# A change to a kernel

A Trainium2 kernel in raw Bass. Each change is traced through the code before it is run; then its result is given, and at the end why.

## The inputs

From the reference program:

~~~python
kernel_name = 'mk_conv_seq_d1_conv_nchw256_22ac59'
~~~

The reference program's inputs, by name, type and shape:

~~~text
x: float32 [8, 256, 56, 56]
L0_conv_xq_w: float32 [512, 128]
L0_conv_xq_b: float32 [512]
L0_conv_xk_w: float32 [512, 128]
L0_conv_xk_b: float32 [512]
L0_conv_xv_w: float32 [512, 128]
L0_conv_xv_b: float32 [512]
L0_conv_xp_w: float32 [128, 512]
L0_conv_xp_b: float32 [128]
L0_conv_rel_x: float32 [4, 3136]
L0_conv_yq_w: float32 [512, 128]
L0_conv_yq_b: float32 [512]
L0_conv_yk_w: float32 [512, 128]
L0_conv_yk_b: float32 [512]
L0_conv_yv_w: float32 [512, 128]
L0_conv_yv_b: float32 [512]
L0_conv_yp_w: float32 [128, 512]
L0_conv_yp_b: float32 [128]
L0_conv_rel_y: float32 [4, 3136]
L0_conv_cp_w: float32 [256, 256]
L0_conv_cp_b: float32 [256]
L0_conv_m1_w: float32 [512, 256]
L0_conv_m1_b: float32 [512]
L0_conv_m2_w: float32 [256, 512]
L0_conv_m2_b: float32 [256]
L0_conv_ls1: float32 [256, 1, 1]
L0_conv_ls2: float32 [256, 1, 1]
~~~

## The kernel

This version passes the check below. Parts that the changes do not touch are left out, as marked.

~~~python
from contextlib import ExitStack
import concourse.bass as bass
from concourse import mybir
F32 = mybir.dt.float32
F32R = mybir.dt.float32r
ALU = mybir.AluOpType
ACT = mybir.ActivationFunctionType
AX_X = mybir.AxisListType.X
P = 128
B, DIM, L = 8, 256, 56
HW = L * L
NH = 4
HALF = DIM // 2
HD = DIM // 2
SCALE = float(HD) ** -0.5
T = DIM // P
FT = 2 * DIM // P
SEQ = 4
BLK = 2 * SEQ * L
STEPS_IMG = L // (2 * SEQ)
STEPS = B * STEPS_IMG
LQ = L // NH
PAD = 64
QW = 2 * SEQ * L
NCOL = 30
C_QB, C_VB, C_PB, C_CPB, C_M1B, C_M2B, C_LS1, C_LS2 = 0, 8, 16, 18, 20, 24, 26, 28
def axial_block_kernel(nc, x, wq, wk, wv, wpT, cpT, m1T, m2T, columns, ls_rows, rel_tiled, out):
    ctx = ExitStack()
    with ctx:
        def sb(name, shape, dt=F32):
            return ctx.enter_context(nc.sbuf_tensor(name, shape, dt))
        def bank(name):
            return ctx.enter_context(nc.psum_tensor(name, [P, 512], F32))
        def sem(name):
            return ctx.enter_context(nc.semaphore(name))
        ident = sb("ident", [P, P])
        cols = sb("cols", [P, NCOL])
# ... lines 38 to 44 left out
        cp_w = sb("cp_w", [P, T, DIM])
        m1_hi = sb("m1_hi", [P, T, 2 * DIM], F32R)
        m1_lo = sb("m1_lo", [P, T, 2 * DIM], F32R)
        m2_w = sb("m2_w", [P, FT, DIM])
        m2_hi = sb("m2_hi", [P, FT, DIM], F32R)
        m2_lo = sb("m2_lo", [P, FT, DIM], F32R)
        cp_bias = sb("cp_bias", [P, T])
        m2_bias = sb("m2_bias", [P, T])
# ... lines 53 to 67 left out
        ax = sb("ax", [P, HW])
        ay = sb("ay", [P, 2 * HW])
        x_tail = sb("x_tail", [P, T, BLK])
        cp_in = sb("cp_in", [P, T, BLK])
        net = sb("net", [P, T, BLK])
        net_hi = sb("net_hi", [P, T, BLK], F32R)
        net_lo = sb("net_lo", [P, T, BLK], F32R)
        hid = sb("hid", [P, FT, BLK])
        hid_hi = sb("hid_hi", [P, FT, BLK], F32R)
        hid_lo = sb("hid_lo", [P, FT, BLK], F32R)
# ... lines 78 to 87 left out
        ps_mlp = [bank("ps_mlp0"), bank("ps_mlp1")]
# ... lines 89 to 93 left out
        ident_made = sem("ident_made")
# ... lines 95 to 99 left out
        tail_loaded = sem("tail_loaded")
        stored = sem("stored")
# ... lines 102 to 122 left out
        o_out = sem("o_out")
        cpin_made = sem("cpin_made")
        cp_done = sem("cp_done")
        net_made = sem("net_made")
        nethi_made = sem("nethi_made")
        netlo_made = sem("netlo_made")
        m1_done = sem("m1_done")
        hid_made = sem("hid_made")
        hidhi_made = sem("hidhi_made")
        hidlo_made = sem("hidlo_made")
        m2_done = sem("m2_done")
        out_made = sem("out_made")
        x_v = x
        out_v = out
        def chunk_of(ap, c, t0, nt):
            src = ap[bass.ds(c // STEPS_IMG, 1), t0 * P:(t0 + nt) * P, bass.ds((c % STEPS_IMG) * BLK, BLK)]
            return src.rearrange("b (t p) n -> p (b t) n", p=P)
        def y_block(buf, s):
            v = buf[:, :].rearrange("p (a h w) -> p a w h", a=2, h=L)
            img, q = s // STEPS_IMG, s % STEPS_IMG
            return v[:, bass.ds(img % 2, 1), bass.ds(q * 2 * SEQ, 2 * SEQ), :].rearrange("p a w h -> p (a w) h")
        block = ctx.enter_context(nc.Block())
        @block.sync
        def _(sp):
            for b in range(T):
                for w, src in enumerate((wq, wk, wv, wpT)):
                    sp.dma_start(stage[:, b, w], src[b].rearrange("(h d) c -> d h c", d=P)).then_inc(weights_in, 16)
            sp.dma_start(st_cp, cpT.rearrange("(t p) o -> p t o", p=P)).then_inc(weights_in, 16)
            sp.dma_start(st_m1, m1T.rearrange("(t p) o -> p t o", p=P)).then_inc(weights_in, 16)
            sp.dma_start(st_m2, m2T.rearrange("(t p) o -> p t o", p=P)).then_inc(weights_in, 16)
            for q in range(STEPS_IMG):
                sp.dma_start(y_image[:, q * BLK:(q + 1) * BLK], chunk_of(x_v, q, 1, 1)[:, 0, :]).then_inc(y_loaded, 16)
            sp.dma_start(x_raw[:, :], chunk_of(x_v, 0, 0, 1)[:, 0, :]).then_inc(x_loaded, 16)
            def load_y(s):
                sp.wait_ge(xpad_made, 2 * s + 2)
                sp.wait_ge(xlo_made, 2 * s + 2)
                n = s + STEPS_IMG
                at = (n // STEPS_IMG) % 2 * HW + n % STEPS_IMG * BLK
                sp.dma_start(y_image[:, bass.ds(at, BLK)], chunk_of(x_v, n, 1, 1)[:, 0, :]).then_inc(y_loaded, 16)
            def load_x(s):
                sp.wait_ge(xpad_made, 2 * s - 1)
                sp.wait_ge(xlo_made, 2 * s - 1)
                sp.dma_start(x_raw[:, :], chunk_of(x_v, s, 0, 1)[:, 0, :]).then_inc(x_loaded, 16)
            def load_tail(c):
                sp.dma_start(x_tail[:, :, :], chunk_of(x_v, c, 0, T)).then_inc(tail_loaded, 16)
            def step(s, y=False, xr=False, tail=False, more=False):
                c = s - STEPS_IMG
                if y:
                    load_y(s)
                if more:
                    sp.wait_ge(net_made, 2 * c + 2)
                    load_tail(c + 1)
                if xr:
                    load_x(s + 2)
                if tail:
                    sp.wait_ge(out_made, 2 * c + 4)
                    sp.dma_start(chunk_of(out_v, c, 0, T), net[:, :, :]).then_inc(stored, 16)
            load_x(1)
            with sp.Fori(0, STEPS_IMG) as s:
                step(s, y=True, xr=True)
            load_tail(0)
            with sp.Fori(STEPS_IMG, STEPS - STEPS_IMG) as s:
                step(s, y=True, xr=True, tail=True, more=True)
            with sp.Fori(STEPS - STEPS_IMG, STEPS - 2) as s:
                step(s, xr=True, tail=True, more=True)
            with sp.Fori(STEPS - 2, STEPS + STEPS_IMG - 1) as s:
                step(s, tail=True, more=True)
            step(STEPS + STEPS_IMG - 1, tail=True)
            sp.wait_ge(stored, 16 * (STEPS + 1))
        @block.tensor
        def _(pe):
# ... lines 194 to 220 left out
            def three(ps, w_hi, w_lo, a_hi, a_lo, first, last):
                mm(ps, w_lo, a_hi, start=first, stop=False)
                mm(ps, w_hi, a_lo, start=False, stop=False)
                return mm(ps, w_hi, a_hi, start=False, stop=last)
# ... lines 225 to 235 left out
            def scores(g, blk, k):
                br, kk = k // 2, k % 2
                pe.wait_ge(u_out, 4 * blk + 4)
                if not isinstance(g, int) or g:
                    pe.wait_ge(added, g)
                for pair in range(2):
                    for hp in range(2):
                        for sq in range(2):
                            n = 4 * kk + 2 * pair + sq
                            at = ((pair * 2 + hp) * 2 + sq) * L
                            last = mm(ps_score[:, at:at + L],
                                      u[:, br, n, 2 * hp:2 * hp + 2, :].rearrange("p h i -> p (h i)"),
                                      x_pad[:, br, n, 0:L], start=True, stop=True)
                last.then_inc(s_done, 1)
# ... lines 250 to 257 left out
            def weigh(g, k, more):
                pe.wait_ge(pt_out, g + 2)
                pe.wait_ge(xt_out, g + 2 if more else g + 1)
                pe.wait_ge(z1_out, g + 1)
                pe.wait_ge(z0_out, g + 1)
                for pair in range(2):
                    for sq in range(2):
                        rows = slice(PAD * sq, PAD * sq + L)
                        last = mm(ps_z[sq][:, pair * NH * L:(pair + 1) * NH * L], x_t[rows, k % 2, pair, :],
                                  prob_t[rows, pair, :], start=True, stop=True)
                last.then_inc(z_done, 1)
            def queries(m, blk, h, bk, free):
                br = h[1]
                pe.wait_ge(xhi_made, blk + 1)
                pe.wait_ge(xlo_made, blk + 1)
                if free is not None:
                    pe.wait_ge(*free)
                three(ps_un[bk][:, 0:BLK], u_hi[:, br, h[0]], u_lo[:, br, h[0]], x_hi[:, br, :], x_lo[:, br, :],
                      True, True).then_inc(u_done, 1)
            def project(blk, br, g, bk, free):
                pe.wait_ge(z0_out, g + 2)
                pe.wait_ge(z1_out, g + 2)
                pe.wait_ge(*free)
                n = BLK // NH
                for h in range(NH):
                    for m in range(NH):
                        last = mm(ps_un[bk][:, h * n:(h + 1) * n], o_w[:, br, h, m],
                                  z[:, h, m].rearrange("p s i -> p (s i)"), start=(m == 0), stop=(m == NH - 1))
                last.then_inc(o_done, 1)
            def mlp(c, k):
                if k == 0:
                    for t in range(T):
                        pe.wait_ge(cpin_made, 2 * c + 2)
                        pe.wait_ge(out_made, 2 * c + 1 + t)
                        for i in range(T):
                            last = mm(ps_mlp[t][:, 0:BLK], cp_w[:, i, t * P:(t + 1) * P], cp_in[:, i, :],
                                      start=(i == 0), stop=(i == T - 1))
                        last.then_inc(cp_done, 1)
                if k == 2:
                    for t in range(FT):
                        pe.wait_ge(nethi_made, c + 1)
                        pe.wait_ge(netlo_made, c + 1)
                        if t < 2:
                            pe.wait_ge(net_made, 2 * c + 1 + t)
                        else:
                            pe.wait_ge(hid_made, 4 * c + t - 1)
                        for i in range(T):
                            last = three(ps_mlp[t % 2][:, 0:BLK], m1_hi[:, i, t * P:(t + 1) * P],
                                         m1_lo[:, i, t * P:(t + 1) * P], net_hi[:, i, :], net_lo[:, i, :],
                                         i == 0, i == T - 1)
                        last.then_inc(m1_done, 1)
                if k == 3:
                    for t in range(T):
                        pe.wait_ge(hidhi_made, c + 2)
                        pe.wait_ge(hidlo_made, 2 * c + 4)
                        pe.wait_ge(hid_made, 4 * c + 4)
                        for i in range(FT):
                            last = three(ps_mlp[t][:, 0:BLK], m2_hi[:, i, t * P:(t + 1) * P],
                                         m2_lo[:, i, t * P:(t + 1) * P], hid_hi[:, i, :], hid_lo[:, i, :],
                                         i == 0, i == FT - 1)
                        last.then_inc(m2_done, 1)
            jobs = [("u", 0), ("u", 1), ("u", 2), ("u", 3), ("o", 0), ("u", 4), ("u", 5), ("u", 6), ("u", 7), ("o", 1)]
            def freed(s, n, emitted):
                for j in range(n - 2, -1, -2):
                    kind, i = jobs[j]
                    if kind == "o":
                        return o_out, 2 * s + i + 3
                    if i in emitted:
                        return u_out, 8 * s + 6 + i + 1
                return (u_out, 8 * s + 6) if n == 0 or n == 1 and isinstance(s, int) and s == 0 else (o_out, 2 * s + 2)
            def step(s, tail, last=False):
                emitted = set()
                n = 0
                for k in range(4):
                    g = 4 * s + k
                    more = not (last and k == 3)
                    if more:
                        values_t(g + 1, (k + 1) % 4)
                    probs_t(g)
                    if more:
                        scores(g + 1, 2 * s + (k + 1) // 2, (k + 1) % 4)
                    weigh(g, k, more)
                    for hh in range(2):
                        if not (last and k > 0):
                            head = 2 * ((k + 3) % 2) + hh
                            blk = 2 * s + (k + 3) // 2
                            queries(None, blk, (head, (k + 3) // 2 % 2), n % 2, freed(s, n, emitted))
                            emitted.add(2 * k + hh)
                        n += 1
                    if tail:
                        mlp(s - STEPS_IMG, k)
                    if k % 2:
                        project(2 * s + k // 2, k // 2, g, n % 2, freed(s, n, emitted))
                        n += 1
# ... lines 352 to 357 left out
            with pe.Fori(STEPS_IMG, STEPS - 1) as s:
                step(s, True)
            step(STEPS - 1, True, last=True)
            with pe.Fori(STEPS, STEPS + STEPS_IMG) as s:
                for k in range(4):
                    mlp(s - STEPS_IMG, k)
        @block.scalar
        def _(act):
            act.dma_start(cols[:, :], columns).then_inc(rel_in, 16)
            for n in range(2):
                act.dma_start(ls_bc[:, n, :], ls_rows[n:n + 1, :].to_broadcast([P, DIM])).then_inc(rel_in, 16)
            act.wait_ge(rel_zeroed, 1)
            for b in range(T):
                for h in range(NH):
                    w = 2 * L - 1
                    src = rel_tiled[b, h, L - 1:L - 1 + L * (w - 1)].rearrange("(i j) -> i j", j=w - 1)[:, 0:L]
                    for sq in range(2):
                        act.dma_start(rel[PAD * (h % 2):PAD * (h % 2) + L, b, h // 2, sq, :], src).then_inc(rel_in, 16)
            for b in range(T):
                act.wait_ge(prep_mm, b + 1)
                nc.scalar.activation(u_hi[:, b].rearrange("p h c -> p (h c)"), ps_un[0][:, :], ACT.Copy,
                                     scale=SCALE).then_inc(prep_act, 1)
# ... lines 380 to 391 left out
            def exps(g):
                act.wait_ge(shifted, g + 1)
                if not isinstance(g, int) or g:
                    act.wait_ge(prob_made, g)
                nc.scalar.activation(expd[:, :], score[:, :], ACT.Exp).then_inc(exped, 1)
            def step(s, tail, last=False):
                n = 0
                c = s - STEPS_IMG
                for k in range(4):
                    g = 4 * s + k
                    act.wait_ge(pt_done, g + 1)
                    act.wait_ge(z_done, g + 1)
                    nc.scalar.activation(prob_t[:, :, :].rearrange("p a (h m i) -> p (a h) m i", m=NH, i=LQ),
                                         ps_pt[:, :].rearrange("p (n i m) -> p n m i", i=PAD // NH, m=NH)[:, :, :, 0:LQ],
                                         ACT.Copy).then_inc(pt_out, 1)
                    if not (last and k == 3):
                        exps(g + 1)
                    act.wait_ge(z_done, g + 2)
                    if k % 2 == 0:
                        act.wait_ge(o_done, 2 * s + k // 2 + 1)
                    take_z(nc.scalar, 1, k).then_inc(z1_out, 1)
                    for hh in range(2):
                        if not (last and k > 0):
                            bank_of[0] = n % 2
                            query_out(8 * s + 2 * k + 6 + hh, 2 * s + (k + 3) // 2, 2 * ((k + 3) % 2) + hh,
                                      (k + 3) // 2 % 2)
                        n += 1
                    n += k % 2
                    if tail:
                        mlp(c, k)
            def take_z(eng, sq, k):
                src = ps_z[sq][:, 0:2 * NH * L].rearrange("p (a n i) -> p a n i", a=2, i=LQ)
                dst = z[:, :, :, :, :].rearrange("p h m (q a s) i -> p q s a (h m) i", q=2, a=2)[:, k % 2, sq]
                return eng.activation(dst, src, ACT.Copy)
            def mlp(c, k):
                if k == 0:
                    act.wait_ge(net_made, 2 * c + 2)
                    act.wait_ge(m1_done, 4 * c + 4)
                    nc.scalar.activation(net_hi[:, :, :].rearrange("p t n -> p (t n)"),
                                         net[:, :, :].rearrange("p t n -> p (t n)"), ACT.Copy).then_inc(nethi_made, 1)
                if k == 2:
                    act.wait_ge(hidhi_made, c + 1)
                    act.wait_ge(hidlo_made, 2 * c + 2)
                    for t in range(FT):
                        act.wait_ge(m1_done, 4 * c + t + 5)
                        nc.scalar.activation(hid[:, t, :], ps_mlp[t % 2][:, 0:BLK], ACT.Gelu,
                                             bias=cols[:, C_M1B + t:C_M1B + t + 1]).then_inc(hid_made, 1)
            act.wait_ge(prep_dve, 19)
            act.wait_ge(pads_zeroed, 3)
            for m in range(6):
                query_out(m, m // 4, m % 4, m // 4)
# ... lines 443 to 445 left out
            with act.Fori(STEPS_IMG, STEPS - 1) as s:
                step(s, True)
            step(STEPS - 1, True, last=True)
            with act.Fori(STEPS, STEPS + STEPS_IMG) as s:
                for k in range(4):
                    mlp(s - STEPS_IMG, k)
        @block.vector
        def _(dve):
            nc.vector.memset(rel[:, :, :, :, :], 0.0).then_inc(rel_zeroed, 1)
# ... lines 455 to 460 left out
            for b in range(T):
# ... lines 462 to 464 left out
                nc.vector.scalar_tensor_tensor(out=u_lo[:, b].rearrange("p h c -> p (h c)"), in0=ps_un[0][:, :],
                                               scalar=SCALE, in1=u_hi[:, b].rearrange("p h c -> p (h c)").bitcast(F32),
                                               op0=ALU.mult, op1=ALU.subtract).then_inc(prep_dve, 1)
                for h in range(NH):
                    nc.vector.tensor_copy(o_w[:, b, h].rearrange("p m o -> p (m o)"), ps_o[h][:, :]).then_inc(prep_dve, 1)
# ... lines 470 to 485 left out
            nc.vector.tensor_tensor(m1_lo[:, :, :].rearrange("p t o -> p (t o)"), st_m1.rearrange("p t o -> p (t o)"),
                                    m1_hi[:, :, :].rearrange("p t o -> p (t o)").bitcast(F32),
                                    ALU.subtract).then_inc(prep_dve, 1)
            dve.wait_ge(prep_dve, 17)
            nc.vector.tensor_tensor(m2_lo[:, :, :].rearrange("p t o -> p (t o)"),
                                    m2_w[:, :, :].rearrange("p t o -> p (t o)"),
                                    m2_hi[:, :, :].rearrange("p t o -> p (t o)").bitcast(F32),
                                    ALU.subtract).then_inc(prep_dve, 1)
            dve.wait_ge(prep_dve, 19)
            dve.wait_ge(pads_zeroed, 3)
            dve.sem_inc(z0_out, 1)
            dve.sem_inc(o_out, 2)
            dve.sem_inc(hidhi_made, 1)
            dve.sem_inc(hidlo_made, 2)
            dve.sem_inc(out_made, 2)
            dve.sem_inc(stored, 16)
            def split_hi(blk, s, br):
                if br == 0:
                    dve.wait_ge(x_loaded, 16 * s + 16)
                    src = x_raw[:, :].rearrange("p (s i) -> p s i", i=L)
                else:
                    dve.wait_ge(y_loaded, 16 * STEPS_IMG * (s // STEPS_IMG + 1))
                    src = y_block(y_image, s)
                if not isinstance(blk, int) or blk >= 2:
                    dve.wait_ge(u_done, 4 * blk - 4)
                nc.vector.tensor_scalar(x_hi[:, br, :].rearrange("p (s i) -> p s i", i=L), src, 1.0, None,
                                        ALU.mult).then_inc(xhi_made, 1)
            def pad(blk, s, br):
                src = x_raw[:, :].rearrange("p (s i) -> p s i", i=L) if br == 0 else y_block(y_image, s)
                if not isinstance(blk, int) or blk >= 2:
                    dve.wait_ge(s_done, 2 * blk)
                    dve.wait_ge(xt_done, 2 * blk - 2)
                nc.vector.tensor_scalar(x_pad[:, br, :, 0:L], src, 1.0, None, ALU.mult).then_inc(xpad_made, 1)
# ... lines 519 to 547 left out
            def step(s, tail, last=False):
                c = s - STEPS_IMG
                for k in range(4):
                    g = 4 * s + k
                    more = not (last and k == 3)
                    if more:
                        values_out(g + 1, (k + 1) % 4)
                        softmax_a(g + 1, (k + 1) % 4)
                    dve.wait_ge(z_done, g + 2)
                    if k % 2 == 0:
                        dve.wait_ge(o_done, 2 * s + k // 2 + 1)
                    src = ps_z[0][:, 0:2 * NH * L].rearrange("p (a n i) -> p a n i", a=2, i=LQ)
                    dst = z[:, :, :, :, :].rearrange("p h m (q a s) i -> p q s a (h m) i", q=2, a=2)[:, k % 2, 0]
                    nc.vector.tensor_copy(dst, src).then_inc(z0_out, 1)
                    if more:
                        softmax_b(g + 1)
                    if not last:
                        if k % 2 == 0:
                            split_hi(2 * s + 2 + k // 2, s + 1, k // 2)
                        else:
                            pad(2 * s + 2 + k // 2, s + 1, k // 2)
                    if tail:
                        mlp(c, k)
                    if k % 2:
                        dve.wait_ge(o_done, 2 * s + k // 2 + 2)
                        if tail:
                            dve.wait_ge(cpin_made, 2 * c + 2)
                        src = ps_un[(4 if k == 1 else 9) % 2][:, 0:BLK].rearrange("p (n s i) -> p n s i", n=NH, i=LQ)
                        if k == 1:
                            dst = ax[:, bass.ds(s % STEPS_IMG * BLK, BLK)].rearrange("p (s n i) -> p n s i", n=NH, i=LQ)
                        else:
                            dst = y_block(ay, s).rearrange("p s (n i) -> p n s i", n=NH)
                        bias = o_bias[:, k // 2, :].unsqueeze(2).unsqueeze(3).to_broadcast([P, NH, 2 * SEQ, LQ])
                        nc.vector.tensor_tensor(dst, src, bias, ALU.add).then_inc(o_out, 1)
            def mlp(c, k):
                if k == 0:
                    for t in range(T):
                        dve.wait_ge(cp_done, 2 * c + t + 3)
                        dve.wait_ge(stored, 16 * c + 16)
                        dve.wait_ge(tail_loaded, 16 * c + 16)
                        nc.vector.scalar_tensor_tensor(out=net[:, t, :], in0=ps_mlp[t][:, 0:BLK],
                                                       scalar=cp_bias[:, t:t + 1], in1=x_tail[:, t, :],
                                                       op0=ALU.add, op1=ALU.add).then_inc(net_made, 1)
                if k == 3:
                    dve.wait_ge(hid_made, 4 * c + 4)
                    dve.wait_ge(m2_done, 2 * c + 2)
                    nc.vector.tensor_copy(hid_hi[:, :, :].rearrange("p t n -> p (t n)"),
                                          hid[:, :, :].rearrange("p t n -> p (t n)")).then_inc(hidhi_made, 1)
                    dve.wait_ge(hidhi_made, c + 2)
                    nc.vector.tensor_tensor(hid_lo[:, 0:2, :].rearrange("p t n -> p (t n)"),
                                            hid[:, 0:2, :].rearrange("p t n -> p (t n)"),
                                            hid_hi[:, 0:2, :].rearrange("p t n -> p (t n)").bitcast(F32),
                                            ALU.subtract).then_inc(hidlo_made, 1)
                    for t in range(T):
                        dve.wait_ge(m2_done, 2 * c + t + 3)
                        nc.vector.scalar_tensor_tensor(out=net[:, t, :], in0=ps_mlp[t][:, 0:BLK],
                                                       scalar=m2_bias[:, t:t + 1], in1=net[:, t, :],
                                                       op0=ALU.add, op1=ALU.add).then_inc(out_made, 1)
            for b in range(T):
                split_hi(b, 0, b)
                pad(b, 0, b)
# ... lines 609 to 613 left out
            with dve.Fori(STEPS_IMG, STEPS - 1) as s:
                step(s, True)
            step(STEPS - 1, True, last=True)
            with dve.Fori(STEPS, STEPS + STEPS_IMG) as s:
                for k in range(4):
                    mlp(s - STEPS_IMG, k)
        @block.gpsimd
        def _(pool):
            nc.gpsimd.memset(ident[:, :], 0.0).then_inc(ident_made, 1)
            pool.wait_ge(ident_made, 1)
            nc.gpsimd.affine_select(out=ident[:, :], in_=ident[:, :], compare_op=ALU.not_equal, fill=1.0, base=0,
                                    pattern=[[-1, P]], channel_multiplier=1).then_inc(ident_made, 1)
            pool.wait_ge(pads_zeroed, 3)
            def split_lo(blk, s, br):
                pool.wait_ge(xhi_made, blk + 1)
                pool.wait_ge(ident_made, 2)
                src = x_raw[:, :].rearrange("p (s i) -> p s i", i=L) if br == 0 else y_block(y_image, s)
                nc.gpsimd.tensor_tensor(x_lo[:, br, :].rearrange("p (s i) -> p s i", i=L), src,
                                        x_hi[:, br, :].rearrange("p (s i) -> p s i", i=L).bitcast(F32),
                                        ALU.subtract).then_inc(xlo_made, 1)
            def normalise(g):
                pool.wait_ge(inverted, g + 1)
                if not isinstance(g, int) or g:
                    pool.wait_ge(pt_done, g)
                nc.gpsimd.tensor_tensor(prob[:, :, 0:L], expd[:, :].rearrange("p (n j) -> p n j", j=L),
                                        row_rec[:, :].unsqueeze(2).to_broadcast([P, 8, L]),
                                        ALU.mult).then_inc(prob_made, 1)
            def mlp(c, k, s):
                if k == 0:
                    pool.wait_ge(tail_loaded, 16 * c + 16)
                    pool.wait_ge(o_out, 2 * s + 2 if s is not None else 2 * STEPS + 2)
                    pool.wait_ge(cp_done, 2 * c + 2)
                    pool.wait_ge(ident_made, 2)
                    at = c % STEPS_IMG * BLK
                    nc.gpsimd.tensor_tensor(cp_in[:, 0, :], ax[:, bass.ds(at, BLK)], x_tail[:, 0, :],
                                            ALU.add).then_inc(cpin_made, 1)
                    nc.gpsimd.tensor_tensor(cp_in[:, 1, :], ay[:, bass.ds(at + c // STEPS_IMG % 2 * HW, BLK)],
                                            x_tail[:, 1, :], ALU.add).then_inc(cpin_made, 1)
                if k == 1:
                    pool.wait_ge(nethi_made, c + 1)
                    pool.wait_ge(m1_done, 4 * c + 4)
                    nc.gpsimd.tensor_tensor(net_lo[:, :, :].rearrange("p t n -> p (t n)"),
                                            net[:, :, :].rearrange("p t n -> p (t n)"),
                                            net_hi[:, :, :].rearrange("p t n -> p (t n)").bitcast(F32),
                                            ALU.subtract).then_inc(netlo_made, 1)
                if k == 3:
                    pool.wait_ge(hidhi_made, c + 2)
                    nc.gpsimd.tensor_tensor(hid_lo[:, 2:4, :].rearrange("p t n -> p (t n)"),
                                            hid[:, 2:4, :].rearrange("p t n -> p (t n)"),
                                            hid_hi[:, 2:4, :].rearrange("p t n -> p (t n)").bitcast(F32),
                                            ALU.subtract).then_inc(hidlo_made, 1)
            def step(s, tail, last=False):
                for k in range(4):
                    if tail:
                        mlp(s - STEPS_IMG, k, s)
                    if not (last and k == 3):
                        normalise(4 * s + k + 1)
                    if not last and k % 2 == 0:
                        split_lo(2 * s + 2 + k // 2, s + 1, k // 2)
            for b in range(T):
                split_lo(b, 0, b)
            normalise(0)
            with pool.Fori(0, STEPS_IMG) as s:
                step(s, False)
            with pool.Fori(STEPS_IMG, STEPS - 1) as s:
                step(s, True)
            step(STEPS - 1, True, last=True)
            with pool.Fori(STEPS, STEPS + STEPS_IMG) as s:
                for k in range(4):
                    mlp(s - STEPS_IMG, k, None)
def kernel(**inputs):
    import numpy as np
    import concourse.bacc as bacc
    from concourse.bass_utils import run_bass_kernel_spmd
    p = {k.removeprefix("L0_conv_"): np.asarray(v) for k, v in inputs.items()}
    def columns(v):
        return v.reshape(-1, P).T
# ... lines 691 to 694 left out
    arrays = {
# ... lines 696 to 705 left out
        "rel_tiled": np.tile(rel_rows, (1, 1, L)),
# ... lines 707 to 709 left out
    args = [nc.dram_tensor(k, v.shape, mybir.dt.from_np(v.dtype), kind="ExternalInput").ap() for k, v in arrays.items()]
    o = nc.dram_tensor("out", (B, DIM, HW), F32, kind="ExternalOutput").ap()
# ... lines 712 to 715 left out
~~~

## The check

Each version is built for the chip and then run in the instruction-level simulator with its race detector on. The run must end, and the outputs must be finite and agree with the reference within bounds. A version can fail by a data race, a semaphore race, a deadlock, NaN or inf, wrong values, a read of memory that it has not written, or a refusal by the build. The simulator fills memory that was never written with NaN and refuses most reads of bytes that still belong to an earlier tile.

## Change 1, to the kernel above

~~~diff
--- before.py
+++ after.py
@@ -19,6 +19,7 @@
 BLK = 2 * SEQ * L
 STEPS_IMG = L // (2 * SEQ)
 STEPS = B * STEPS_IMG
+LAST = STEPS - STEPS_IMG
 LQ = L // NH
 PAD = 64
 QW = 2 * SEQ * L
@@ -69,7 +70,7 @@
         ay = sb("ay", [P, 2 * HW])
         x_tail = sb("x_tail", [P, T, BLK])
         cp_in = sb("cp_in", [P, T, BLK])
-        net = sb("net", [P, T, BLK])
+        nets = [sb("net0", [P, T, BLK]), sb("net1", [P, T, BLK])]
         net_hi = sb("net_hi", [P, T, BLK], F32R)
         net_lo = sb("net_lo", [P, T, BLK], F32R)
         hid = sb("hid", [P, FT, BLK])
@@ -129,7 +130,8 @@
         m1_done = sem("m1_done")
         hid_made = sem("hid_made")
         hidhi_made = sem("hidhi_made")
-        hidlo_made = sem("hidlo_made")
+        hidlo_a_made = sem("hidlo_a_made")
+        hidlo_b_made = sem("hidlo_b_made")
         m2_done = sem("m2_done")
         out_made = sem("out_made")
         x_v = x
@@ -176,7 +178,13 @@
                     load_x(s + 2)
                 if tail:
                     sp.wait_ge(out_made, 2 * c + 4)
-                    sp.dma_start(chunk_of(out_v, c, 0, T), net[:, :, :]).then_inc(stored, 16)
+                    sp.dma_start(chunk_of(out_v, c, 0, T), nets[0][:, :, :]).then_inc(stored, 16)
+            def last_image(c, buf, more=True):
+                if more:
+                    sp.wait_ge(net_made, 2 * c + 4)
+                    load_tail(c + 2)
+                sp.wait_ge(out_made, 2 * c + 4)
+                sp.dma_start(chunk_of(out_v, c, 0, T), nets[buf][:, :, :]).then_inc(stored, 16)
             load_x(1)
             with sp.Fori(0, STEPS_IMG) as s:
                 step(s, y=True, xr=True)
@@ -185,9 +193,16 @@
                 step(s, y=True, xr=True, tail=True, more=True)
             with sp.Fori(STEPS - STEPS_IMG, STEPS - 2) as s:
                 step(s, xr=True, tail=True, more=True)
-            with sp.Fori(STEPS - 2, STEPS + STEPS_IMG - 1) as s:
+            for s in range(STEPS - 2, STEPS):
                 step(s, tail=True, more=True)
-            step(STEPS + STEPS_IMG - 1, tail=True)
+            sp.wait_ge(net_made, 2 * LAST + 2)
+            load_tail(LAST + 1)
+            with sp.Fori(LAST, STEPS - 3, 2) as c:
+                last_image(c, 0)
+                last_image(c + 1, 1)
+            last_image(STEPS - 3, 0)
+            last_image(STEPS - 2, 1, more=False)
+            last_image(STEPS - 1, 0, more=False)
             sp.wait_ge(stored, 16 * (STEPS + 1))
         @block.tensor
         def _(pe):
@@ -284,38 +299,45 @@
                         last = mm(ps_un[bk][:, h * n:(h + 1) * n], o_w[:, br, h, m],
                                   z[:, h, m].rearrange("p s i -> p (s i)"), start=(m == 0), stop=(m == NH - 1))
                 last.then_inc(o_done, 1)
-            def mlp(c, k):
-                if k == 0:
-                    for t in range(T):
-                        pe.wait_ge(cpin_made, 2 * c + 2)
+            def compress(c, first=True):
+                for t in range(T):
+                    pe.wait_ge(cpin_made, 2 * c + 2)
+                    if first:
                         pe.wait_ge(out_made, 2 * c + 1 + t)
-                        for i in range(T):
-                            last = mm(ps_mlp[t][:, 0:BLK], cp_w[:, i, t * P:(t + 1) * P], cp_in[:, i, :],
-                                      start=(i == 0), stop=(i == T - 1))
-                        last.then_inc(cp_done, 1)
-                if k == 2:
-                    for t in range(FT):
-                        pe.wait_ge(nethi_made, c + 1)
-                        pe.wait_ge(netlo_made, c + 1)
-                        if t < 2:
-                            pe.wait_ge(net_made, 2 * c + 1 + t)
-                        else:
-                            pe.wait_ge(hid_made, 4 * c + t - 1)
-                        for i in range(T):
-                            last = three(ps_mlp[t % 2][:, 0:BLK], m1_hi[:, i, t * P:(t + 1) * P],
-                                         m1_lo[:, i, t * P:(t + 1) * P], net_hi[:, i, :], net_lo[:, i, :],
-                                         i == 0, i == T - 1)
-                        last.then_inc(m1_done, 1)
-                if k == 3:
-                    for t in range(T):
-                        pe.wait_ge(hidhi_made, c + 2)
-                        pe.wait_ge(hidlo_made, 2 * c + 4)
-                        pe.wait_ge(hid_made, 4 * c + 4)
-                        for i in range(FT):
-                            last = three(ps_mlp[t][:, 0:BLK], m2_hi[:, i, t * P:(t + 1) * P],
-                                         m2_lo[:, i, t * P:(t + 1) * P], hid_hi[:, i, :], hid_lo[:, i, :],
-                                         i == 0, i == FT - 1)
-                        last.then_inc(m2_done, 1)
+                    else:
+                        pe.wait_ge(hid_made, 4 * c - 1 + t)
+                    for i in range(T):
+                        last = mm(ps_mlp[t][:, 0:BLK], cp_w[:, i, t * P:(t + 1) * P], cp_in[:, i, :],
+                                  start=(i == 0), stop=(i == T - 1))
+                    last.then_inc(cp_done, 1)
+            def expand(c, t, first=True):
+                pe.wait_ge(nethi_made, c + 1)
+                pe.wait_ge(netlo_made, c + 1)
+                if t >= 2:
+                    pe.wait_ge(hid_made, 4 * c + t - 1)
+                elif first:
+                    pe.wait_ge(net_made, 2 * c + 1 + t)
+                else:
+                    pe.wait_ge(out_made, 2 * c + 1 + t)
+                for i in range(T):
+                    last = three(ps_mlp[t % 2][:, 0:BLK], m1_hi[:, i, t * P:(t + 1) * P],
+                                 m1_lo[:, i, t * P:(t + 1) * P], net_hi[:, i, :], net_lo[:, i, :],
+                                 i == 0, i == T - 1)
+                last.then_inc(m1_done, 1)
+            def contract(c, first=True):
+                for t in range(T):
+                    if first:
+                        pe.wait_ge(hid_made, 4 * c + 3 + t)
+                    else:
+                        pe.wait_ge(net_made, 2 * c + 3 + t)
+                    for i in range(FT):
+                        if t == 0 and i % 2 == 0:
+                            pe.wait_ge(hidhi_made, 2 * c + 3 + i // 2)
+                            pe.wait_ge(hidlo_a_made if i == 0 else hidlo_b_made, c + 2)
+                        last = three(ps_mlp[t][:, 0:BLK], m2_hi[:, i, t * P:(t + 1) * P],
+                                     m2_lo[:, i, t * P:(t + 1) * P], hid_hi[:, i, :], hid_lo[:, i, :],
+                                     i == 0, i == FT - 1)
+                    last.then_inc(m2_done, 1)
             jobs = [("u", 0), ("u", 1), ("u", 2), ("u", 3), ("o", 0), ("u", 4), ("u", 5), ("u", 6), ("u", 7), ("o", 1)]
             def freed(s, n, emitted):
                 for j in range(n - 2, -1, -2):
@@ -337,6 +359,10 @@
                     if more:
                         scores(g + 1, 2 * s + (k + 1) // 2, (k + 1) % 4)
                     weigh(g, k, more)
+                    c = s - STEPS_IMG
+                    if tail and k == 1:
+                        expand(c, 0)
+                        expand(c, 1)
                     for hh in range(2):
                         if not (last and k > 0):
                             head = 2 * ((k + 3) % 2) + hh
@@ -344,8 +370,13 @@
                             queries(None, blk, (head, (k + 3) // 2 % 2), n % 2, freed(s, n, emitted))
                             emitted.add(2 * k + hh)
                         n += 1
-                    if tail:
-                        mlp(s - STEPS_IMG, k)
+                    if tail and k == 0:
+                        compress(c)
+                    if tail and k == 1:
+                        expand(c, 2)
+                        expand(c, 3)
+                    if tail and k == 3:
+                        contract(c)
                     if k % 2:
                         project(2 * s + k // 2, k // 2, g, n % 2, freed(s, n, emitted))
                         n += 1
@@ -358,9 +389,17 @@
             with pe.Fori(STEPS_IMG, STEPS - 1) as s:
                 step(s, True)
             step(STEPS - 1, True, last=True)
-            with pe.Fori(STEPS, STEPS + STEPS_IMG) as s:
-                for k in range(4):
-                    mlp(s - STEPS_IMG, k)
+            def last_image(c, more=True):
+                for t in range(FT):
+                    expand(c, t, first=isinstance(c, int) and c == LAST)
+                if more:
+                    compress(c + 1, first=False)
+                contract(c, first=not more)
+            compress(LAST)
+            last_image(LAST)
+            with pe.Fori(LAST + 1, STEPS - 1) as c:
+                last_image(c)
+            last_image(STEPS - 1, more=False)
         @block.scalar
         def _(act):
             act.dma_start(cols[:, :], columns).then_inc(rel_in, 16)
@@ -410,6 +449,9 @@
                     if k % 2 == 0:
                         act.wait_ge(o_done, 2 * s + k // 2 + 1)
                     take_z(nc.scalar, 1, k).then_inc(z1_out, 1)
+                    if tail and k == 1:
+                        hidden(c, 0)
+                        hidden(c, 1)
                     for hh in range(2):
                         if not (last and k > 0):
                             bank_of[0] = n % 2
@@ -417,25 +459,28 @@
                                       (k + 3) // 2 % 2)
                         n += 1
                     n += k % 2
-                    if tail:
-                        mlp(c, k)
+                    if tail and k == 0:
+                        split_net(c, 0)
+                    if tail and k == 1:
+                        hidden(c, 2)
+                        hidden(c, 3)
             def take_z(eng, sq, k):
                 src = ps_z[sq][:, 0:2 * NH * L].rearrange("p (a n i) -> p a n i", a=2, i=LQ)
                 dst = z[:, :, :, :, :].rearrange("p h m (q a s) i -> p q s a (h m) i", q=2, a=2)[:, k % 2, sq]
                 return eng.activation(dst, src, ACT.Copy)
-            def mlp(c, k):
-                if k == 0:
-                    act.wait_ge(net_made, 2 * c + 2)
-                    act.wait_ge(m1_done, 4 * c + 4)
-                    nc.scalar.activation(net_hi[:, :, :].rearrange("p t n -> p (t n)"),
-                                         net[:, :, :].rearrange("p t n -> p (t n)"), ACT.Copy).then_inc(nethi_made, 1)
-                if k == 2:
-                    act.wait_ge(hidhi_made, c + 1)
-                    act.wait_ge(hidlo_made, 2 * c + 2)
-                    for t in range(FT):
-                        act.wait_ge(m1_done, 4 * c + t + 5)
-                        nc.scalar.activation(hid[:, t, :], ps_mlp[t % 2][:, 0:BLK], ACT.Gelu,
-                                             bias=cols[:, C_M1B + t:C_M1B + t + 1]).then_inc(hid_made, 1)
+            def split_net(c, buf):
+                act.wait_ge(net_made, 2 * c + 2)
+                act.wait_ge(m1_done, 4 * c + 4)
+                nc.scalar.activation(net_hi[:, :, :].rearrange("p t n -> p (t n)"),
+                                     nets[buf][:, :, :].rearrange("p t n -> p (t n)"), ACT.Copy).then_inc(nethi_made, 1)
+            def hidden(c, t):
+                if t == 0:
+                    act.wait_ge(hidhi_made, 2 * c + 2)
+                    act.wait_ge(hidlo_a_made, c + 1)
+                    act.wait_ge(hidlo_b_made, c + 1)
+                act.wait_ge(m1_done, 4 * c + t + 5)
+                nc.scalar.activation(hid[:, t, :], ps_mlp[t % 2][:, 0:BLK], ACT.Gelu,
+                                     bias=cols[:, C_M1B + t:C_M1B + t + 1]).then_inc(hid_made, 1)
             act.wait_ge(prep_dve, 19)
             act.wait_ge(pads_zeroed, 3)
             for m in range(6):
@@ -446,9 +491,16 @@
             with act.Fori(STEPS_IMG, STEPS - 1) as s:
                 step(s, True)
             step(STEPS - 1, True, last=True)
-            with act.Fori(STEPS, STEPS + STEPS_IMG) as s:
-                for k in range(4):
-                    mlp(s - STEPS_IMG, k)
+            def last_image(c, buf, more=True):
+                for t in range(FT):
+                    hidden(c, t)
+                if more:
+                    split_net(c + 1, 1 - buf)
+            split_net(LAST, 0)
+            with act.Fori(LAST, STEPS - 1, 2) as c:
+                last_image(c, 0)
+                last_image(c + 1, 1)
+            last_image(STEPS - 1, 0, more=False)
         @block.vector
         def _(dve):
             nc.vector.memset(rel[:, :, :, :, :], 0.0).then_inc(rel_zeroed, 1)
@@ -495,8 +547,8 @@
             dve.wait_ge(pads_zeroed, 3)
             dve.sem_inc(z0_out, 1)
             dve.sem_inc(o_out, 2)
-            dve.sem_inc(hidhi_made, 1)
-            dve.sem_inc(hidlo_made, 2)
+            dve.sem_inc(hidhi_made, 2)
+            dve.sem_inc(hidlo_a_made, 1)
             dve.sem_inc(out_made, 2)
             dve.sem_inc(stored, 16)
             def split_hi(blk, s, br):
@@ -566,8 +618,12 @@
                             split_hi(2 * s + 2 + k // 2, s + 1, k // 2)
                         else:
                             pad(2 * s + 2 + k // 2, s + 1, k // 2)
-                    if tail:
-                        mlp(c, k)
+                    if tail and k == 0:
+                        add_net(c, 0, 16 * c + 16)
+                    if tail and k == 1:
+                        split_hidden(c)
+                    if tail and k == 3:
+                        add_out(c, 0)
                     if k % 2:
                         dve.wait_ge(o_done, 2 * s + k // 2 + 2)
                         if tail:
@@ -579,30 +635,31 @@
                             dst = y_block(ay, s).rearrange("p s (n i) -> p n s i", n=NH)
                         bias = o_bias[:, k // 2, :].unsqueeze(2).unsqueeze(3).to_broadcast([P, NH, 2 * SEQ, LQ])
                         nc.vector.tensor_tensor(dst, src, bias, ALU.add).then_inc(o_out, 1)
-            def mlp(c, k):
-                if k == 0:
-                    for t in range(T):
-                        dve.wait_ge(cp_done, 2 * c + t + 3)
-                        dve.wait_ge(stored, 16 * c + 16)
-                        dve.wait_ge(tail_loaded, 16 * c + 16)
-                        nc.vector.scalar_tensor_tensor(out=net[:, t, :], in0=ps_mlp[t][:, 0:BLK],
-                                                       scalar=cp_bias[:, t:t + 1], in1=x_tail[:, t, :],
-                                                       op0=ALU.add, op1=ALU.add).then_inc(net_made, 1)
-                if k == 3:
-                    dve.wait_ge(hid_made, 4 * c + 4)
-                    dve.wait_ge(m2_done, 2 * c + 2)
-                    nc.vector.tensor_copy(hid_hi[:, :, :].rearrange("p t n -> p (t n)"),
-                                          hid[:, :, :].rearrange("p t n -> p (t n)")).then_inc(hidhi_made, 1)
-                    dve.wait_ge(hidhi_made, c + 2)
-                    nc.vector.tensor_tensor(hid_lo[:, 0:2, :].rearrange("p t n -> p (t n)"),
-                                            hid[:, 0:2, :].rearrange("p t n -> p (t n)"),
-                                            hid_hi[:, 0:2, :].rearrange("p t n -> p (t n)").bitcast(F32),
-                                            ALU.subtract).then_inc(hidlo_made, 1)
-                    for t in range(T):
-                        dve.wait_ge(m2_done, 2 * c + t + 3)
-                        nc.vector.scalar_tensor_tensor(out=net[:, t, :], in0=ps_mlp[t][:, 0:BLK],
-                                                       scalar=m2_bias[:, t:t + 1], in1=net[:, t, :],
-                                                       op0=ALU.add, op1=ALU.add).then_inc(out_made, 1)
+            def add_net(c, buf, free):
+                for t in range(T):
+                    dve.wait_ge(cp_done, 2 * c + t + 3)
+                    dve.wait_ge(stored, free)
+                    dve.wait_ge(tail_loaded, 16 * c + 16)
+                    nc.vector.scalar_tensor_tensor(out=nets[buf][:, t, :], in0=ps_mlp[t][:, 0:BLK],
+                                                   scalar=cp_bias[:, t:t + 1], in1=x_tail[:, t, :],
+                                                   op0=ALU.add, op1=ALU.add).then_inc(net_made, 1)
+            def split_hidden(c):
+                dve.wait_ge(m2_done, 2 * c + 2)
+                for t in (0, 2):
+                    dve.wait_ge(hid_made, 4 * c + t + 2)
+                    nc.vector.tensor_copy(hid_hi[:, t:t + 2, :].rearrange("p t n -> p (t n)"),
+                                          hid[:, t:t + 2, :].rearrange("p t n -> p (t n)")).then_inc(hidhi_made, 1)
+                dve.wait_ge(hidhi_made, 2 * c + 3)
+                nc.vector.tensor_tensor(hid_lo[:, 0:2, :].rearrange("p t n -> p (t n)"),
+                                        hid[:, 0:2, :].rearrange("p t n -> p (t n)"),
+                                        hid_hi[:, 0:2, :].rearrange("p t n -> p (t n)").bitcast(F32),
+                                        ALU.subtract).then_inc(hidlo_a_made, 1)
+            def add_out(c, buf):
+                for t in range(T):
+                    dve.wait_ge(m2_done, 2 * c + t + 3)
+                    nc.vector.scalar_tensor_tensor(out=nets[buf][:, t, :], in0=ps_mlp[t][:, 0:BLK],
+                                                   scalar=m2_bias[:, t:t + 1], in1=nets[buf][:, t, :],
+                                                   op0=ALU.add, op1=ALU.add).then_inc(out_made, 1)
             for b in range(T):
                 split_hi(b, 0, b)
                 pad(b, 0, b)
@@ -614,9 +671,16 @@
             with dve.Fori(STEPS_IMG, STEPS - 1) as s:
                 step(s, True)
             step(STEPS - 1, True, last=True)
-            with dve.Fori(STEPS, STEPS + STEPS_IMG) as s:
-                for k in range(4):
-                    mlp(s - STEPS_IMG, k)
+            def last_image(c, buf, more=True):
+                split_hidden(c)
+                if more:
+                    add_net(c + 1, 1 - buf, 16 * c + 16)
+                add_out(c, buf)
+            add_net(LAST, 0, 16 * LAST + 16)
+            with dve.Fori(LAST, STEPS - 1, 2) as c:
+                last_image(c, 0)
+                last_image(c + 1, 1)
+            last_image(STEPS - 1, 0, more=False)
         @block.gpsimd
         def _(pool):
             nc.gpsimd.memset(ident[:, :], 0.0).then_inc(ident_made, 1)
@@ -638,38 +702,43 @@
                 nc.gpsimd.tensor_tensor(prob[:, :, 0:L], expd[:, :].rearrange("p (n j) -> p n j", j=L),
                                         row_rec[:, :].unsqueeze(2).to_broadcast([P, 8, L]),
                                         ALU.mult).then_inc(prob_made, 1)
-            def mlp(c, k, s):
-                if k == 0:
-                    pool.wait_ge(tail_loaded, 16 * c + 16)
-                    pool.wait_ge(o_out, 2 * s + 2 if s is not None else 2 * STEPS + 2)
-                    pool.wait_ge(cp_done, 2 * c + 2)
-                    pool.wait_ge(ident_made, 2)
-                    at = c % STEPS_IMG * BLK
-                    nc.gpsimd.tensor_tensor(cp_in[:, 0, :], ax[:, bass.ds(at, BLK)], x_tail[:, 0, :],
-                                            ALU.add).then_inc(cpin_made, 1)
-                    nc.gpsimd.tensor_tensor(cp_in[:, 1, :], ay[:, bass.ds(at + c // STEPS_IMG % 2 * HW, BLK)],
-                                            x_tail[:, 1, :], ALU.add).then_inc(cpin_made, 1)
-                if k == 1:
-                    pool.wait_ge(nethi_made, c + 1)
-                    pool.wait_ge(m1_done, 4 * c + 4)
-                    nc.gpsimd.tensor_tensor(net_lo[:, :, :].rearrange("p t n -> p (t n)"),
-                                            net[:, :, :].rearrange("p t n -> p (t n)"),
-                                            net_hi[:, :, :].rearrange("p t n -> p (t n)").bitcast(F32),
-                                            ALU.subtract).then_inc(netlo_made, 1)
-                if k == 3:
-                    pool.wait_ge(hidhi_made, c + 2)
-                    nc.gpsimd.tensor_tensor(hid_lo[:, 2:4, :].rearrange("p t n -> p (t n)"),
-                                            hid[:, 2:4, :].rearrange("p t n -> p (t n)"),
-                                            hid_hi[:, 2:4, :].rearrange("p t n -> p (t n)").bitcast(F32),
-                                            ALU.subtract).then_inc(hidlo_made, 1)
+            def add_input(c):
+                pool.wait_ge(o_out, 2 * (STEPS_IMG * (c // STEPS_IMG) + STEPS_IMG) + 2)
+                pool.wait_ge(tail_loaded, 16 * c + 16)
+                pool.wait_ge(cp_done, 2 * c + 2)
+                pool.wait_ge(ident_made, 2)
+                at = c % STEPS_IMG * BLK
+                nc.gpsimd.tensor_tensor(cp_in[:, 0, :], ax[:, bass.ds(at, BLK)], x_tail[:, 0, :],
+                                        ALU.add).then_inc(cpin_made, 1)
+                nc.gpsimd.tensor_tensor(cp_in[:, 1, :], ay[:, bass.ds(at + c // STEPS_IMG % 2 * HW, BLK)],
+                                        x_tail[:, 1, :], ALU.add).then_inc(cpin_made, 1)
+            def split_net(c, buf):
+                pool.wait_ge(nethi_made, c + 1)
+                pool.wait_ge(m1_done, 4 * c + 4)
+                nc.gpsimd.tensor_tensor(net_lo[:, :, :].rearrange("p t n -> p (t n)"),
+                                        nets[buf][:, :, :].rearrange("p t n -> p (t n)"),
+                                        net_hi[:, :, :].rearrange("p t n -> p (t n)").bitcast(F32),
+                                        ALU.subtract).then_inc(netlo_made, 1)
+            def split_hidden(c):
+                pool.wait_ge(hidhi_made, 2 * c + 4)
+                nc.gpsimd.tensor_tensor(hid_lo[:, 2:4, :].rearrange("p t n -> p (t n)"),
+                                        hid[:, 2:4, :].rearrange("p t n -> p (t n)"),
+                                        hid_hi[:, 2:4, :].rearrange("p t n -> p (t n)").bitcast(F32),
+                                        ALU.subtract).then_inc(hidlo_b_made, 1)
             def step(s, tail, last=False):
+                c = s - STEPS_IMG
                 for k in range(4):
-                    if tail:
-                        mlp(s - STEPS_IMG, k, s)
+                    if tail and k == 0:
+                        add_input(c)
+                    if tail and k == 1:
+                        split_net(c, 0)
+                    if tail and k == 2:
+                        split_hidden(c)
                     if not (last and k == 3):
                         normalise(4 * s + k + 1)
                     if not last and k % 2 == 0:
                         split_lo(2 * s + 2 + k // 2, s + 1, k // 2)
+            pool.sem_inc(hidlo_b_made, 1)
             for b in range(T):
                 split_lo(b, 0, b)
             normalise(0)
@@ -678,9 +747,18 @@
             with pool.Fori(STEPS_IMG, STEPS - 1) as s:
                 step(s, True)
             step(STEPS - 1, True, last=True)
-            with pool.Fori(STEPS, STEPS + STEPS_IMG) as s:
-                for k in range(4):
-                    mlp(s - STEPS_IMG, k, None)
+            def last_image(c, buf, more=True):
+                if more:
+                    add_input(c + 1)
+                split_hidden(c)
+                if more:
+                    split_net(c + 1, 1 - buf)
+            add_input(LAST)
+            split_net(LAST, 0)
+            with pool.Fori(LAST, STEPS - 1, 2) as c:
+                last_image(c, 0)
+                last_image(c + 1, 1)
+            last_image(STEPS - 1, 0, more=False)
 def kernel(**inputs):
     import numpy as np
     import concourse.bacc as bacc
~~~

### Trace

1. Hunks in order.
- Constant `LAST` = 56 - 7 = 49.
- `net` becomes `nets[0]` and `nets[1]`, each 2·448·4 = 3584 bytes per partition.
- `hidlo_made` becomes `hidlo_a_made` and `hidlo_b_made`.
- SP: stores read `nets[0]`; `last_image` handles chunks 49 to 55.
- PE: `mlp` becomes `compress`, `expand`, `contract` on `ps_mlp[0..1]`; expand moves to k = 1; an interleaved last image is added.
- ACT: `split_net` at k = 0, `hidden` at k = 1, `last_image`.
- DVE: initial increments change; `add_net` at k = 0, `split_hidden` at k = 1, `add_out` at k = 3, `last_image`.
- Pool: `add_input` with a new `o_out` bound, `split_net` at k = 1, `split_hidden` at k = 2, `last_image`.

2. Space and names. One more 3584-byte buffer and one more semaphore. The SBUF total cannot be formed, because lines 38 to 44 and 53 to 67 are left out. Every printed use of `net` and `hidlo_made` is replaced. The operands keep their dtypes and memories: Pool still touches only SBUF, and ACT and DVE read PSUM.

3. Steady PSUM use. Initial counts implied by unchanged waits are `cp_done` 2, `m1_done` 4, `m2_done` 2; their increments are in unprinted lines. `compress(c)` waits `out_made >= 2*c+1+t`; with the initial 2, this is `add_out(c-1)` of tile t. `expand(c,0/1)` waits `net_made >= 2*c+1+t`, so the bank has been read. `expand(c,2)` waits `hid_made >= 4*c+1`, which is `hidden(c,0)`. `contract(c)` waits `4*c+3+t`, which is `hidden(c,2+t)`. At c = 0 these are 1/2, 1/2, 1/2 and 3/4. Each names the last reader of its bank.

4. Does contract read `hid_hi` and `hid_lo` too early? `hidhi_made` starts at 2 and grows by 2 per chunk. Tiles 0,1 wait for 2c+3, tiles 2,3 for 2c+4; the two copies increment in that order on DVE's FIFO. `hidlo_a_made` and `hidlo_b_made` start at 1 each, from `dve.sem_inc` and `pool.sem_inc`, and reach c+2. The waits at i = 0 and i = 2 cover the following tile and the t = 1 pass.

5. Overwrites of the hidden tiles. `hidden(c,0)` waits `hidhi_made >= 2c+2` and both low counts at c+1, so all readers of `hid` for c-1 are done. `split_hidden` on DVE waits `m2_done >= 2c+2`, meaning contract(c-1) finished. Pool writes `hid_lo[:, 2:4]` only after `hidhi_made >= 2c+4`, which follows that wait. DVE reads its own `hid_hi[:, 0:2]` after waiting for 2c+3. The Trainium skill says a same-engine read after write needs such a semaphore, and it is here.

6. Can the moved work close a cycle in a steady step? At k = 0 Pool issues `add_input`, PE `compress` after queries, DVE `add_net`, ACT `split_net`. At k = 1 Pool starts with `split_net(c,0)`, needing only `nethi_made >= c+1` and old m1 work. PE weighs before `expand(c,0)`, so ACT's `z_done >= g+2` can pass and `hidden(c,0)` finds m1_done 4c+5. ACT's query outputs need queries issued after `expand(c,1)`, and that needs no hidden output. `expand(c,2)` needs `hidden(c,0)`, already earlier on ACT.

7. DVE k = 1 has `pad` before `split_hidden`. `pad` waits `s_done >= 2*blk` = 4s+4. The initial value is not printed, so suppose the worst, zero: scores(4s+3) at PE k = 2 must come first. PE gets there after project(k = 1), needing z copies that DVE and ACT issued earlier and bank reads by ACT. No printed wait on that road needs `split_hidden(c)`; probs_t and values_t are left out. Pool's `normalise(4s+2)` follows `split_net`, which is not blocked. No cycle closes in the printed lines.

8. k = 2 and 3. Pool `split_hidden` waits on DVE k = 1. PE contract at k = 3 comes before project, and DVE `add_out` comes before the o_done wait. So `m2_done` arrives before DVE asks for project. The chain runs forward.

9. The weaker Pool wait. Formerly `o_out >= 2*s+2`; now `2*(7*(c//7)+7)+2`. For c = 0 it is 16, steps 0 to 6 complete; for c = 10 it is 30, steps to 13; for c = 48 it is 100; for c = 49 to 55 it is 114, the full total. Chunk c needs ax from step c and all of its image in ay, both inside the bound. Later DVE writes to ax at step c+7 wait `cpin_made >= 2*c+2`; later ay writes go to the other half during the next image. Nothing is read half-written.

10. Last image, PE. `compress(49)` waits out_made 99, 100. `expand(49,0/1)` uses net_made. `compress(50, first=False)` waits `hid_made >= 4*50-1+t` = 199, 200, which is hidden(49,2) and (49,3). `contract(49, first=False)` waits net_made 101, 102: add_net(50). `expand(50,0)` waits out_made 101 = 2 + 98 + 1, add_out(49,0). At c = 55, `first` is false for expand and true for contract: hid_made 223, 224. Every bank handover is named.

11. Last image, `nets`. DVE order is split_hidden(c), add_net(c+1, other), add_out(c). `add_net(50,1,800)` needs stores through 48; `add_net(51,0,816)` needs store 49, the previous user of buffer 0. Could an increment of store c fill the count 16c+16 early? Store c waits `out_made >= 2c+4`, after `add_out(c)`, which DVE issues after that wait. Stores 54 and 55 may overlap, but only the total 912 is then awaited. ACT and Pool readers of `nets[buf]` finish before m1 and m2, therefore before `add_out`.

12. `x_tail`. Load 49 comes in step(55), load 50 after net_made 100, load c+2 after net_made 2c+4. That count needs add_net(c+1), which needs compress and so Pool's input add; both readers are done. Loads continue 51, 52, 53, 54 in the SP loop (c = 49, 51) and 55 in `last_image(53)`. No two tail loads are in flight together.

13. Last-image cycle? Pool does add_input(c+1) before split_hidden(c): it needs tail c+1 and cp_done 2c+4, both available. contract(c) needs net c+1, thus compress(c+1), earlier on PE; and hidlo_b, which Pool can supply. ACT split_net(c+1) follows hidden(c,3), waiting net_made 2c+4 and m1_done 4c+8, met by expand(c). Pool split_net(c+1) waits for it. SP's out_made(c-1) wait precedes load c+1, and out(c-1) does not need that tail. No loop.

14. Trip parity. ACT, DVE and Pool loop over 49, 51, 53 and then do 55 in buffer 0; SP covers 49 to 52, then 53/0, 54/1, 55/0. PE covers 49, 50 to 54, 55. All agree.

15. Weighing. No fault stands. The riskiest new access is `add_net(c+1, 1-buf)` writing a buffer that may still be stored; `dve.wait_ge(stored, free)` with 16c+16 closes it. What remains is the unprinted space total, the initial counts and the left-out helpers. The forecast is a pass.

Verdict before the run: it passes the check (chance of passing: 88 in 100).

### Result

The version passed the check.

## Why change 1 passed

A near version failed with a semaphore race:

~~~text
SemaphoreRace: PE (I-1554) waits for semaphore $142 hidlo_made >= 113, which can be met by DVE (I-2668) (incremented it to 113) and also by Pool (I-3007) (incremented it to 114): on hardware the wait may pass after either.
~~~

From that version to this one:

~~~diff
--- before.py
+++ after.py
@@ -131,5 +131,6 @@
         hid_made = sem("hid_made")
         hidhi_made = sem("hidhi_made")
-        hidlo_made = sem("hidlo_made")
+        hidlo_a_made = sem("hidlo_a_made")
+        hidlo_b_made = sem("hidlo_b_made")
         m2_done = sem("m2_done")
         out_made = sem("out_made")
@@ -333,5 +334,5 @@
                         if t == 0 and i % 2 == 0:
                             pe.wait_ge(hidhi_made, 2 * c + 3 + i // 2)
-                            pe.wait_ge(hidlo_made, 2 * c + 3 + i // 2)
+                            pe.wait_ge(hidlo_a_made if i == 0 else hidlo_b_made, c + 2)
                         last = three(ps_mlp[t][:, 0:BLK], m2_hi[:, i, t * P:(t + 1) * P],
                                      m2_lo[:, i, t * P:(t + 1) * P], hid_hi[:, i, :], hid_lo[:, i, :],
@@ -476,5 +477,6 @@
                 if t == 0:
                     act.wait_ge(hidhi_made, 2 * c + 2)
-                    act.wait_ge(hidlo_made, 2 * c + 2)
+                    act.wait_ge(hidlo_a_made, c + 1)
+                    act.wait_ge(hidlo_b_made, c + 1)
                 act.wait_ge(m1_done, 4 * c + t + 5)
                 nc.scalar.activation(hid[:, t, :], ps_mlp[t % 2][:, 0:BLK], ACT.Gelu,
@@ -547,5 +549,5 @@
             dve.sem_inc(o_out, 2)
             dve.sem_inc(hidhi_made, 2)
-            dve.sem_inc(hidlo_made, 2)
+            dve.sem_inc(hidlo_a_made, 1)
             dve.sem_inc(out_made, 2)
             dve.sem_inc(stored, 16)
@@ -652,5 +654,5 @@
                                         hid[:, 0:2, :].rearrange("p t n -> p (t n)"),
                                         hid_hi[:, 0:2, :].rearrange("p t n -> p (t n)").bitcast(F32),
-                                        ALU.subtract).then_inc(hidlo_made, 1)
+                                        ALU.subtract).then_inc(hidlo_a_made, 1)
             def add_out(c, buf):
                 for t in range(T):
@@ -723,5 +725,5 @@
                                         hid[:, 2:4, :].rearrange("p t n -> p (t n)"),
                                         hid_hi[:, 2:4, :].rearrange("p t n -> p (t n)").bitcast(F32),
-                                        ALU.subtract).then_inc(hidlo_made, 1)
+                                        ALU.subtract).then_inc(hidlo_b_made, 1)
             def step(s, tail, last=False):
                 c = s - STEPS_IMG
@@ -737,4 +739,5 @@
                     if not last and k % 2 == 0:
                         split_lo(2 * s + 2 + k // 2, s + 1, k // 2)
+            pool.sem_inc(hidlo_b_made, 1)
             for b in range(T):
                 split_lo(b, 0, b)
~~~

The fragile place is `contract`, which now starts on half of the hidden tiles. DVE writes `hid_lo[:, 0:2]` and Pool writes `hid_lo[:, 2:4]`, and nothing orders those two instructions with each other. The line that keeps it right is `pe.wait_ge(hidlo_a_made if i == 0 else hidlo_b_made, c + 2)`. In the main work only DVE increments the first semaphore and only Pool the second, so each count names one half.

The near version used one semaphore and waited for `2 * c + 3 + i // 2`. At c = 55 and i = 0 that is 113: an initial 2, then 2 for each of 55 earlier chunks gives 112. Either engine can supply the next increment. The message says this: DVE made 113, Pool 114, and "on hardware the wait may pass after either". If Pool came first, PE could read tiles 0 and 1 of `hid_lo` before DVE finished them (not run).

The starting kernel also had both engines increment `hidlo_made`. Its PE wait `2 * c + 4` protected it, because that value needs both increments.

The deciding rule, that a wait must not be satisfiable by different unordered increments, comes from the message. The Trainium skill supports the ground for it: engines run in parallel and synchronise only through semaphores.

The trace in hindsight. The forecast was right. Step 4 came closest: it recounted 1 to c+2 for both low-part semaphores, but never said why two are needed or that each has one incrementing engine. The trace ranked the `nets` buffers as riskiest instead.

Step 13 is false in "SP's out_made(c-1) wait precedes load c+1". In `last_image`, `load_tail(c + 2)` is issued before the `out_made` wait. Load 51 therefore precedes the wait for output 49; the wait ahead of it is for output 48. The absence of a cycle still holds.

Steps 2, 3 and 7 rested partly on left-out lines. The pass settles the SBUF space, the initial counts and the absence of deadlock in the simulator.

To carry over. When a wait for a semaphore's full count is split into waits for partial counts, list which engines increment it. If two unordered engines do, a partial count does not say whose half is ready.
